# A change to a kernel

A Trainium2 kernel in raw Bass. Each change is traced through the code before it is run; then its result is given, and at the end why.

## The inputs

The reference program's inputs, by name, type and shape:

~~~text
x: float32 [3125, 256]
src: int32 [50000]
dst: int32 [50000]
L0_gnn_weight: float32 [256, 256]
L0_gnn_bias: float32 [256]
L1_gnn_W_conv: float32 [256, 128]
L1_gnn_b_conv: float32 [128]
L1_gnn_W_lin: float32 [128, 64]
L1_gnn_b_lin: float32 [64]
L1_gnn_W_dec1: float32 [64, 128]
L1_gnn_b_dec1: float32 [128]
L1_gnn_W_dec2: float32 [128, 256]
L1_gnn_b_dec2: float32 [256]
L2_gnn_W1: float32 [256, 256]
L2_gnn_b1: float32 [256]
L2_gnn_W2: float32 [256, 256]
L2_gnn_b2: float32 [256]
L2_gnn_a: float32 [1]
L3_gnn_W_gc: float32 [256, 256]
L3_gnn_b_gc: float32 [256]
L3_gnn_W_res: float32 [256, 256]
L3_gnn_b_res: float32 [256]
L3_gnn_Wg: float32 [256, 64]
L3_gnn_bg: float32 [64]
L3_gnn_w1: float32 [64, 256, 512]
L3_gnn_b1: float32 [64, 512]
L3_gnn_w2: float32 [64, 512, 256]
L3_gnn_b2: float32 [64, 256]
L3_gnn_gamma: float32 [256]
L3_gnn_beta: float32 [256]
~~~

## The kernel

This version passes the check below. Parts that the changes do not touch are left out, as marked.

~~~python
from contextlib import ExitStack
import concourse.bass as bass
from concourse import mybir
ALU = mybir.AluOpType
ACT = mybir.ActivationFunctionType
AX = mybir.AxisListType
F32 = mybir.dt.float32
F32R = mybir.dt.float32r
BF16 = mybir.dt.bfloat16
F16 = mybir.dt.float16
I32 = mybir.dt.int32
U32 = mybir.dt.uint32
U8 = mybir.dt.uint8
P = 128
TOP = 2
# ... lines 16 to 18 left out
RING = 4
class Steps:
    def __init__(self, eng, sem, per_tile=0):
        self.eng, self.sem, self.per_tile, self.base, self.n = eng, sem, per_tile, 0, 0
    def tile(self, i):
        assert self.n in (0, self.per_tile), (self.n, self.per_tile)
        self.base, self.n = i * self.per_tile, 0
    def done(self, ins):
        self.n += 1
        ins.then_inc(self.sem, 1)
        self.eng.wait_ge(self.sem, self.base + self.n)
def gnn_program(nc, A, out):
    x, src, dst = A["x"], A["src"], A["dst"]
    N, F = x.shape
    E = src.shape[0]
    T = (N + P - 1) // P
    NP = T * P
    LAST = N - (T - 1) * P
    EC = (E + P - 1) // P
    EG = (EC + P - 1) // P
    HC = A["L1_gnn_W_conv"].shape[1]
    HL = A["L1_gnn_W_lin"].shape[1]
    NE, _, H = A["L3_gnn_w1"].shape
# ... lines 42 to 44 left out
    BANK = 512
    NB = (NP + BANK - 1) // BANK
    TPB = BANK // P
    FIELDS, BITS = 6, 3
    FW = 528
    UNROLL = 4
# ... lines 51 to 65 stand in the diff
    a_rev = nc.dram_tensor("counts_dst_on_rows", (T, P, T * P), F32, kind="Internal").ap()
    a_fwd2 = nc.dram_tensor("rests_src_on_rows", (T, P, T * P), F32, kind="Internal").ap()
    a_rev2 = nc.dram_tensor("rests_dst_on_rows", (T, P, T * P), F32, kind="Internal").ap()
    xbuf = nc.dram_tensor("expert_rows_in", (TRASH + TOP * NP, F), F32, kind="Internal").ap()
    ybuf = nc.dram_tensor("expert_rows_out", (YCH * P, F), F32, kind="Internal").ap()
    with ExitStack() as ctx:
        def sb(name, shape, dt=F32):
            return ctx.enter_context(nc.sbuf_tensor(name, shape, dt))
        sems = {}
        def S(name):
            if name not in sems:
                sems[name] = ctx.enter_context(nc.semaphore(name))
            return sems[name]
        X = sb("X", [P, T, F])
        blk = [sb(f"blk{n}", [P, T * P], F32R) for n in range(2)]
# ... lines 81 to 104 left out
        ndst = sb("ndst", [P, T])
        dis = sb("dis", [P, T])
# ... lines 107 to 113 stand in the diff
        G2 = sb("G2", [P, F])
        V = sb("V", [P, F])
# ... lines 116 to 140 left out
        def view(buf, at, n, dt):
            w = 2 if dt in (F32, I32, U32) else 1
            v = buf[:, at:at + n * w]
            return (v if dt == BF16 else v.bitcast(dt)), at + n * w
# ... lines 145 to 151 stand in the diff
        band_rows = [rg(f"band_rows{n}", [P, NP], F32R) for n in range(2)]
        band_cols = [blk[1], rblk]
        outdeg_by = rg("outdeg_by", [P, T, T])
        at = 0
        iota_f, at = view(xsb, at, FW, F16)
        iota_p, at = view(xsb, at, P, F16)
        src_rows_i, at = view(xsb, at, EG * P, I32)
        dst_rows_i, at = view(xsb, at, EG * P, I32)
        src_rows, at = view(xsb, at, EG * P, F32)
        dst_rows, at = view(xsb, at, EG * P, F32)
        chunk_lo, at = view(xsb, at, EG * 32, F32)
        chunk_hi, at = view(xsb, at, EG * 32, F32)
        chunk_id, at = view(xsb, at, EG * P, F32)
        in_band, at = view(xsb, at, EG * P, F32)
# ... lines 166 to 185 stand in the diff
        one_s = one_s.rearrange("p (b s) -> p b s", b=UNROLL)
        one_d, at = view(xsa, at, UNROLL * P, BF16)
        one_d = one_d.rearrange("p (b s) -> p b s", b=UNROLL)
        assert at <= UNROLL * (FW + 2 + P)
# ... lines 190 to 192 left out
        XSb = xsb_scope.enter_context(nc.sbuf_tensor("xsb", [P, T, PARTS, F], F32R))
# ... lines 194 to 198 left out
        mw = over.enter_context(nc.sbuf_tensor("expert_weights", [P, T * PARTS * F * 2], BF16))
        over.close()
        def cut(buf, at, shape, dt=F32):
# ... lines 202 to 208 left out
        at = 0
        top_val, at = cut(mx, at, (T, TOP))
        top_idx, at = cut(mx, at, (T, TOP), U32)
        idxf, at = cut(mx, at, (T, TOP))
        gap, at = cut(mx, at, (T,))
        OH1, at = cut(mx, at, (T, NE))
        chosen, at = cut(mx, at, (T, NE), BF16)
        before_tile, at = cut(mx, at, (T + 1, NE), BF16)
        rk, at = cut(mx, at, (TOP, T))
        slot, at = cut(mx, at, (TOP, T))
        keep, at = cut(mx, at, (TOP, T))
        ecnt, at = cut(mx, at, (NE,))
        eint, at = cut(mx, at, (NE,), I32)
        eincl, at = cut(mx, at, (NE,))
        ebase, at = cut(mx, at, (NE,))
        ecol, at = cut(mx, at, (2,))
        assert at <= 10240
        w1s, w2s, xin, xTs, hTs, yout, b2s, ring = ([] for _ in range(8))
        for base, lot, room in ((mw, ((w1s, (KF, H), RING), (w2s, (HT, F), RING)), T * PARTS * F * 2),
                                (mx, ((xin, (F,), RING), (yout, (F,), RING), (b2s, (F,), RING), (xTs, (F,), 2),
                                      (hTs, (HT, P), 2)), 10240)):
# ... lines 230 to 239 left out
        for n in range(4):
            v, _ = cut(mw, 2 * n * TOP * F, (TOP, F))
            ring.append(v)
        at = 8 * TOP * F
        SQ, at = cut(mw, at, (T, F))
        out_stats, at = cut(mw, at, (T, 6))
        out_mv, at = cut(mw, at, (T, 2))
        out_r, at = cut(mw, at, (T,))
        bn_r, at = cut(mw, at, (KF,))
        assert at <= T * PARTS * F * 2
        psum = ctx.enter_context(nc.psum_tensor("psum", [P, 8, BANK], F32))
# ... lines 251 to 257 left out
        def digit(n):
            return digits[:, n % 2, :].bitcast(U8).rearrange("p (c b) -> p c b", b=4)[:, :, n // 2]
        def of_field(v, n):
            return v[:, n * FW:(n + 1) * FW]
# ... lines 262 to 267 stand in the diff
        SIGNALS = {
            "scaled": ["l0", "h2b"], "part0": ["split", "l0", "l1", "h1a", "h1b", "h2a", "h2b"],
            "summed": ["l0", "l1", "h1a", "h1b", "h2a", "h2b", "l3"],
            "g_turned": ["l0", "l1", "h1b", "l3"], "pre": ["l0", "l1", "l3"], "x_turned": ["l0", "l1", "l3"],
# ... lines 272 to 275 left out
        SIGNALS["part1"] = SIGNALS["part0"]
        SIGNALS["sum_read"] = SIGNALS["low"] = SIGNALS["summed"]
        SIGNALS["gT"], SIGNALS["xT"] = SIGNALS["g_turned"], SIGNALS["x_turned"]
# ... lines 279 to 286 stand in the diff
            pass
        def tiles(e, body):
            pipeline(e, [(0, body)])
        def pipeline(e, stages, whole=None):
            depth = max(lag for lag, _ in stages)
            def turn(it, par, known):
                todo = [(lambda f=f, lag=lag: f(it(lag), (par + lag) % 2)) for lag, f in stages
                        if not known or 0 <= it(lag) < T]
                if whole is None:
                    for f in todo:
                        f()
                else:
                    whole(it, par, todo, known)
            pairs = (T - depth) // 2
            for n in range(depth):
                turn(lambda lag, n=n: n - lag, n % 2, True)
            with e.Fori(0, pairs) as j:
                for u in range(2):
                    turn(lambda lag, u=u: 2 * j + (depth + u - lag), (depth + u) % 2, False)
            for n in range(depth + 2 * pairs, T + depth):
                turn(lambda lag, n=n: n - lag, n % 2, True)
        def sync_moe(e):
            def expert_of(c):
                return e.value_load(etab[0:1, bass.ds(c, 1)], min_val=0, max_val=NE - 1)
            def load_rows(c, n):
                e.dma_start(xin[n], xbuf[bass.ds(c * P, P), :]).then_inc(S(f"rows_in{n}"), 16)
# ... lines 313 to 316 left out
                e.dma_start(w2s[n], A["L3_gnn_w2"][bass.ds(ex, 1), :, :].rearrange("a (k p) f -> p (a k) f", p=P))\
                    .then_inc(S(f"w2_in{n}"), 16)
# ... lines 319 to 325 stand in the diff
                load_w1(ex, c)
# ... lines 327 to 346 left out
            carry_wait(e)
# ... lines 348 to 350 left out
            for g in range(T // SPLIT):
                e.wait_ge(S("out_made"), (g + 1) * SPLIT)
                lo, hi = g * SPLIT, min((g + 1) * SPLIT, T - 1)
# ... lines 354 to 358 left out
        def pe_moe(e):
            for h in range(HT):
                mm = e.transpose(psum[:, 5, h * NE:(h + 1) * NE], b1rows[:, h * P:(h + 1) * P], identF[0:NE, 0:NE])
# ... lines 362 to 364 left out
            for q in range(-(-T // tpb)):
                lo, hi = q * tpb, min(T, (q + 1) * tpb)
# ... lines 367 to 615 left out
        def _(e):
# ... lines 617 to 630 left out
            e.sem_inc(S("edges_loaded"), 1)
# ... lines 632 to 648 left out
            load(col["a"][:, :], A["L2_gnn_a"].rearrange("(p a) -> p a", a=1).to_broadcast([P, 1]))
            def zero_rows(buf, c, n):
# ... lines 651 to 663 stand in the diff
            def store_cols(i, par):
                e.wait_ge(S("band_turned"), TURNS * (i + 1) + 1)
                e.dma_start(a_fwd[bass.ds(i, 1), :, :].rearrange("a p c -> p (a c)"), band_cols[par][:, :].bitcast(F32))\
                    .then_inc(S(f"cols_stored_{par}"), 16)
            pipeline(e, [(1, store_rows), (2, store_cols)])
# ... lines 669 to 675 stand in the diff
            with e.If(is_heavy > 0):
                with e.Fori(0, T) as b:
# ... lines 678 to 683 left out
                            .then_inc(S("rest_stored"), 16)
# ... lines 685 to 717 stand in the diff
            phase_end(e, "load")
            e.wait_ge(S("rows_float"), 2)
            e.wait_ge(S("ident_set"), 1)
            for g in range(EG):
                e.transpose(psum[:, 0, g * P:(g + 1) * P], src_rows[:, g * P:(g + 1) * P], identF[:, :])
                mm = e.transpose(psum[:, 1, g * P:(g + 1) * P], dst_rows[:, g * P:(g + 1) * P], identF[:, :])
            mm.then_inc(S("edges_turned"), 1)
            e.wait_ge(S("chunk_ends"), 2)
            for g in range(EG):
                e.matmul(psum[0:32, 2, g * P:(g + 1) * P], chunk_lo[:, g * 32:(g + 1) * 32], identF[:, :],
                         start=True, stop=True)
                mm = e.matmul(psum[0:32, 3, g * P:(g + 1) * P], chunk_hi[:, g * 32:(g + 1) * 32], identF[:, :],
                              start=True, stop=True)
            mm.then_inc(S("chunk_rows"), 1)
            e.wait_ge(S("band_cols_ready"), 2)
            for k in range(2):
# ... lines 734 to 743 stand in the diff
                        for q in range(2)]
                for o, lo, hi in cuts:
                    e.matmul(o, zrow[:, 0:P], zrow[:, 0:hi - lo], start=True, stop=True)
                def groups(lo, hi):
                    with e.Fori(lo, hi) as g:
                        for u in range(UNROLL):
                            if u == 0:
                                e.wait_ge(S("targets_ready"), g + 1)
                            e.wait_ge(S("sources_ready"), UNROLL * g + u + 1)
                            for o, lo, hi in cuts:
                                mm = e.matmul(o, one_d[:, u, :], one_s[:, u, lo:hi], start=False, stop=True,
                                              skip_group_check=True)
                            mm.then_inc(S("onehots_used"), 1)
                groups(before, middle)
                if side:
                    side()
                groups(middle, upto)
                e.matmul(psum[:, 2 * par + 1, BANK - 1:BANK], zrow[:, 0:P], zrow[:, 0:1], start=True, stop=True)\
                    .then_inc(S("band_summed"), 1)
# ... lines 763 to 769 stand in the diff
                        for k, t in enumerate(tiles_):
                            o = k % 3 * TURNED
                            mm = e.matmul(psum[:, s + k // 3, o:o + TURNED], band_rows[par][:, t * P:(t + 1) * P],
                                          identR[:, :], start=True, stop=True)
                        mm.then_inc(S("band_transposed"), 1)
                return do
# ... lines 776 to 789 stand in the diff
            phase_end(e, "checked")
# ... lines 791 to 798 stand in the diff
                        w = min(BANK, NP - q * BANK)
                        e.matmul(psum[:, q, 0:w], zrow[:, 0:P], zrow[:, 0:w], start=True, stop=True)
                    with e.Fori(UNROLL * before, UNROLL * upto) as k:
                        e.wait_ge(S("wide_ready"), (FIELDS + 1) * (k + 1))
                        for q in range(NB):
                            w = min(BANK, FIELDS * FW - q * BANK)
                            mm = e.matmul(psum[:, q, 0:w], one_d[:, 0, :], wide_s[:, q * BANK:q * BANK + w],
                                          start=False, stop=True, skip_group_check=True)
                        mm.then_inc(S("wide_used"), 1)
# ... lines 808 to 810 left out
                    for n in range(2):
                        for r in range(ROUNDS):
                            e.wait_ge(S("rest_turned"), 2 * ROUNDS * b + ROUNDS * n + r)
                            for t in range(r * ROUND, min(T, (r + 1) * ROUND)):
# ... lines 815 to 818 left out
                                mm = e.matmul(psum[:, 0, o:o + TURNED], v, identR[:, :], start=True, stop=True)
                            mm.then_inc(S("rest_transposed"), 1)
            phase_end(e, "rests")
# ... lines 822 to 828 stand in the diff
                        e.wait_ge(S("tile_sum_read"), past(ph, "sum_read") + i - 1)
# ... lines 830 to 837 stand in the diff
                                carry_wait(e)
                                for k2 in range(T):
                                    rest = e.matmul(o, rblk[:, k2 * P:(k2 + 1) * P], XS[:, k2, :, 0:Fw],
# ... lines 841 to 844 left out
                    if own:
                        mm = e.matmul(o, identR[:, 0:P],
                                      XS[:, bass.ds(i, 1), :, 0:Fw].rearrange("p a s f -> p (a s) f"),
                                      start=False, stop=True)
                    mm.then_inc(S("tile_summed"), 1)
# ... lines 850 to 857 left out
            def turn(ph, need, sig, o, a, nt):
                def step(i, par):
                    e.wait_ge(S("tile_" + need), past(ph, need) + i + 1)
                    v = a[par] if isinstance(a, list) else a
                    for k in range(nt):
                        mm = e.transpose(o[:, k * P:(k + 1) * P], v[:, k * P:(k + 1) * P], identF[:, :])
                    mm.then_inc(S("tile_" + sig), 1)
                return step
            def dense(ph, need, sig, o, pairs):
                def step(i, par):
# ... lines 868 to 874 left out
                    for n_, (l, r) in enumerate(pairs):
                        mm = e.matmul(v, l, r, start=(n_ == 0), stop=(n_ == len(pairs) - 1))
# ... lines 877 to 906 left out
        def _(e):
# ... lines 908 to 910 left out
            def read_words(b, par):
                e.wait_ge(S("band_summed"), b + 1)
                if not (isinstance(b, int) and b < 2):
                    e.wait_ge(S("digits_cut"), 2 * (b - 1))
# ... lines 915 to 917 left out
            def out_rounds(lo, hi):
                def do(b, par):
                    if lo == 0:
                        e.wait_ge(S(f"cols_stored_{par}"), 8 * (b - par))
                    for r in range(lo, hi):
                        e.wait_ge(S("band_transposed"), TURNS * b + r + 1)
                        s, tiles_ = turned_tiles(par, r)
                        n, banks = min(len(tiles_), 3), -(-len(tiles_) // 3)
                        turned = psum[:, s:s + banks, 0:n * TURNED].rearrange("p g (t c) -> p g t c", c=TURNED)
                        e.activation(outdeg_by[:, bass.ds(b, 1), r * TURN:r * TURN + n * banks]
                                     .rearrange("p a (g t) -> p (a g) t", t=n), turned[:, :, :, P], ACT.Copy)
                        e.activation(band_cols[par][:, r * TURN * P:(r * TURN + n * banks) * P]
# ... lines 930 to 936 stand in the diff
            with e.If(is_heavy > 0):
                with e.Fori(0, T) as b:
                    e.wait_ge(S("rest_stored"), 64 * b)
                    e.wait_ge(S("wide_summed"), b + 1)
                    e.activation(band_rows[0][:, :], psf[:, 0:NP], ACT.Copy).then_inc(S("plane0_made"), 1)
                    for n in range(2):
                        for r in range(ROUNDS):
                            w = min(T, (r + 1) * ROUND) - r * ROUND
                            e.wait_ge(S("rest_transposed"), 2 * ROUNDS * b + ROUNDS * n + r + 1)
                            e.activation(band_cols[n][:, r * ROUND * P:(r * ROUND + w) * P]
                                         .rearrange("p (t c) -> p t c", c=P),
                                         psum[:, 0, 0:w * TURNED].rearrange("p (t c) -> p t c", c=TURNED)[:, :, 0:P],
                                         ACT.Copy).then_inc(S("rest_turned"), 1)
                    e.activation(outdeg_by[:, bass.ds(b, 1), :].rearrange("p a t -> p (a t)"),
                                 psum[:, 7, 0:2 * T].rearrange("p (t two) -> p t two", two=2)[:, :, 0],
                                 ACT.Copy).then_inc(S("rest_degrees"), 1)
# ... lines 953 to 955 left out
            def split_a(ph, need, a, XS, w):
                def do(i, par):
                    e.wait_ge(S("tile_" + need), past(ph, need) + i + 1)
                    e.activation(XS[:, bass.ds(i, 1), 0, 0:w].rearrange("p a f -> p (a f)"), pick(a, par), ACT.Copy)\
                        .then_inc(S("tile_part0"), 1)
                return do
            def low(ph, w, scale):
                def do(i, par):
                    e.wait_ge(S("tile_summed"), past(ph, "summed") + i + 1)
                    e.wait_ge(S("tile_sum_read"), past(ph, "sum_read") + i)
                    e.activation(Lo[:, 0:w], agg[par][:, w:2 * w], ACT.Copy, scale=scale[:, bass.ds(i, 1)])\
                        .then_inc(S("tile_low"), 1)
                return 1, do
            def copy(ph, need, sig, o, a, func=ACT.Copy, **kw):
                def do(i, par):
                    e.wait_ge(S("tile_" + need), past(ph, need) + i + 1)
                    e.activation(o, pick(a, par), func, **kw).then_inc(S("tile_" + sig), 1)
# ... lines 973 to 1002 left out
        def _(e):
# ... lines 1004 to 1024 left out
            ends = scr1[:, 0:2 * EG]
# ... lines 1026 to 1028 left out
            e.tensor_copy(chunk_lo.rearrange("p (g b) -> p g b", g=EG),
                          ends[:, 0:EG].unsqueeze(2).to_broadcast([P, EG, 32])).then_inc(S("chunk_ends"), 1)
            e.tensor_copy(chunk_hi.rearrange("p (g b) -> p g b", g=EG),
                          ends[:, EG:2 * EG].unsqueeze(2).to_broadcast([P, EG, 32])).then_inc(S("chunk_ends"), 1)
# ... lines 1033 to 1039 left out
            st.done(e.scalar_tensor_tensor(scol, fcol, float(-FW), srccol, ALU.mult, ALU.add))
            st.done(e.tensor_scalar(icol, icol, 1, None, ALU.bitwise_and))
            st.done(e.scalar_tensor_tensor(icol, fcol, 4.0, icol, ALU.mult, ALU.subtract))
# ... lines 1043 to 1048 stand in the diff
            B = slice(0, 32)
            st.done(e.tensor_scalar(in_band[B, :], psum[B, 2, :], bandcol[B, 3:4], None, ALU.is_le))
# ... lines 1051 to 1064 left out
            br = bandrow[0:1, :]
            st.done(e.tensor_copy(br[:, 0:64], psum[0:1, 4, 0:64]))
            st.done(e.tensor_tensor(scr1[0:1, 0:32], br[:, 32:64], br[:, 0:32], ALU.subtract))
            groups = words[0][0:1, 0:32]
            st.done(e.tensor_scalar(groups, scr1[0:1, 0:32], float(UNROLL - 1), None, ALU.add))
# ... lines 1070 to 1134 stand in the diff
                st.done(e.tensor_reduce(outdeg[:, :], outdeg_by[:, :, :].rearrange("p b t -> p t b"), AX.X, ALU.add))
            sum_outdeg()
            st.done(e.tensor_reduce(totals[:, 0:1], outdeg[:, :], AX.X, ALU.add))
            st.done(e.tensor_reduce(totals[:, 1:2], indeg[:, :], AX.X, ALU.add))
            e.sem_inc(S("degrees_summed"), 1)
            e.wait_ge(S("edges_summed"), 1)
            st.done(e.tensor_copy(totals[:, :], psum[:, 0, 0:2]))
            st.done(e.tensor_tensor(heavy[0:1, 0:1], totals[0:1, 0:1], totals[0:1, 1:2], ALU.is_lt))
            phase_end(e, "checked")
# ... lines 1144 to 1150 stand in the diff
                    e.wait_ge(S("plane1_made"), b + 1)
            phase_end(e, "rests")
# ... lines 1153 to 1158 left out
            e.sem_inc(S("degrees_read"), 1)
# ... lines 1160 to 1165 left out
            def split_v(ph, a, XS, w, i):
                e.wait_ge(S("tile_part0"), past(ph, "part0") + i + 1)
                e.tensor_tensor(XS[:, bass.ds(i, 1), 1, 0:w].rearrange("p a f -> p (a f)"), a,
                                XS[:, bass.ds(i, 1), 0, 0:w].rearrange("p a f -> p (a f)").bitcast(F32),
                                ALU.subtract).then_inc(S("tile_part1"), 1)
            def read_sum(ph, i, par, w, scale, o=None):
                e.wait_ge(S("tile_low"), past(ph, "low") + i + 1)
                e.scalar_tensor_tensor((G if o is None else o)[:, 0:w], agg[par][:, 0:w], tcol(scale, i), Lo[:, 0:w],
                                       ALU.mult, ALU.add).then_inc(S("tile_sum_read"), 1)
# ... lines 1175 to 1203 left out
                st0.done(e.tensor_tensor(V[:, :], pD[par], bc["l0"][:, :], ALU.add))
# ... lines 1205 to 1264 left out
            def l3_x4(i, par):
                e.wait_ge(S("tile_pre"), past("l3", "pre") + i + 1)
                e.wait_ge(S("tile_x4_kept"), past("l3", "x4_kept") + i)
                e.tensor_tensor(V[:, :], pD[0], bc["gc"][:, :], ALU.add).then_inc(S("tile_x4_made"), 1)
            def l3_top(i, par):
                st4.tile(i)
                e.wait_ge(S("tile_logits"), past("l3", "logits") + i + 1)
                st4.done(e.tensor_tensor(U[:, 0:NE], pD2[par][:, 0:NE], bgb[:, :], ALU.add))
                carry_wait(e)
                st4.done(e.max(max8[:, :], U[:, 0:NE]))
                carry_wait(e)
# ... lines 1276 to 1278 left out
                e.wait_ge(S("tile_top"), past("l3", "top") + i + 1)
# ... lines 1280 to 1282 left out
        def _(e):
            e.memset(identF[:, :], 0.0).then_inc(S("pool_cleared"), 1)
            e.wait_ge(S("pool_cleared"), 1)
            e.affine_select(out=identF[:, :], in_=identF[:, :], compare_op=ALU.not_equal, fill=1.0, base=0,
                            pattern=[[-1, P]], channel_multiplier=1).then_inc(S("ident_set"), 1)
            e.iota(iota_f, [[1, FW]], base=0, channel_multiplier=0, allow_small_or_imprecise_dtypes=True)\
                .then_inc(S("iotas_set"), 1)
            e.iota(iota_p, [[1, P]], base=0, channel_multiplier=0, allow_small_or_imprecise_dtypes=True)\
                .then_inc(S("iotas_set"), 1)
            e.iota(chunk_id, [[1, EG * P]], base=0, channel_multiplier=0, allow_small_or_imprecise_dtypes=True)\
# ... lines 1293 to 1299 stand in the diff
            e.memset(valid[:, :], 1.0).then_inc(S("masks_set"), 1)
            e.wait_ge(S("masks_set"), 3)
            e.affine_select(out=triB[:, :], in_=triB[:, :], compare_op=ALU.is_gt, fill=0.0, base=0,
                            pattern=[[1, P]], channel_multiplier=-1).then_inc(S("masks_set"), 1)
            e.affine_select(out=vmask[:, :], in_=vmask[:, :], compare_op=ALU.is_ge, fill=0.0, base=LAST - 1,
                            pattern=[[0, P]], channel_multiplier=-1).then_inc(S("masks_set"), 1)
            e.affine_select(out=valid[:, :], in_=valid[:, :], compare_op=ALU.is_ge, fill=0.0, base=N - 1,
                            pattern=[[-P, T]], channel_multiplier=-1).then_inc(S("masks_set"), 1)
            e.iota(iota_e[:, :], [[1, NE]], base=0, channel_multiplier=0, allow_small_or_imprecise_dtypes=True)\
                .then_inc(S("masks_set"), 1)
            e.iota(trash[:, :, :], [[NP, TOP], [P, T]], base=TRASH, channel_multiplier=1,
                   allow_small_or_imprecise_dtypes=True).then_inc(S("masks_set"), 1)
# ... lines 1312 to 1314 left out
            e.wait_ge(S("masks_set"), 9)
            phase_end(e, "load")
# ... lines 1317 to 1329 stand in the diff
                e.tensor_copy(indeg[:, bass.ds(b, 1)], words[par][:, FW:FW + 1]).then_inc(S("degree_kept"), 1)
                if not (isinstance(b, int) and b < 2):
# ... lines 1332 to 1344 stand in the diff
            for n in (nsrc, ndst, dis):
# ... lines 1346 to 1349 left out
            def norm_tile(ph, lag):
                def body(i, par):
                    e.wait_ge(S("tile_moments"), past(ph, "moments") + i + 1)
                    carry_wait(e)
# ... lines 1354 to 1362 left out
            norm_tile("l0", 2)
            norm_tile("l1", 3)
# ... lines 1365 to 1367 left out
            norm_tile("h2b", 1)
            def l3_own(i, par):
                e.wait_ge(S("tile_x_turned"), past("l3", "x_turned") + i)
# ... lines 1371 to 1397 left out
~~~

## The check

Each version is built for the chip and then run in the instruction-level simulator with its race detector on. The run must end, and the outputs must be finite and agree with the reference within bounds. A version can fail by a data race, a semaphore race, a deadlock, NaN or inf, wrong values, a read of memory that it has not written, or a refusal by the build. The simulator fills memory that was never written with NaN and refuses most reads of bytes that still belong to an earlier tile. The race detector takes semaphore waits and drains, with what follows from them, as order. Queue order serves between TensorE's matmuls and transposes, except in the row-tile case below; on another engine it does not order a compute instruction's write after an earlier compute instruction's read, whatever the distance. It also counts as data races, when nothing orders them, two engines on one PSUM bank and 32-partition quadrant, reads included; two matmuls from different row tiles of one tiling mode into one bank and quadrant; and two Pool instructions in which different Q7 cores both read or both write the same 16 partitions, the cores being counted from each operand's start partition. A wait on an engine's compute instruction covers its earlier compute instructions. Most reads of SBUF or PSUM bytes last written under another tensor's name are refused, padding included.

## Change 1, to the kernel above

~~~diff
--- before.py
+++ after.py
@@ -51,15 +51,15 @@
     TURN = 6
     TURNS = -(-T // TURN)
     SPLIT = 5
+    CUT = (T + 1) // 2 * P
     ROUND = 3
     TURNED = P + 2
     ROUNDS = -(-T // ROUND)
     MAXCH = TOP * N // P + NE
     MAXCH = -(-MAXCH // RING) * RING
-    ZROWS = 12
-    NCH = -(-(MAXCH + RING) // ZROWS) * ZROWS
-    YROWS = -(-NCH // (3 * (T // 2 - 1)))
-    YCH = YROWS * 3 * (T // 2 - 1)
+    ZROWS = -(-(MAXCH + RING) // (T - 3))
+    NCH = MAXCH + RING
+    YCH = ZROWS * (T - 3)
     TRASH = NCH * P
     assert FIELDS * FW >= N and FW == 16 * 33 and T % 2 == 1 and T % SPLIT == 0 and NCH <= P and F == 256 and HC == P
     a_fwd = nc.dram_tensor("counts_src_on_rows", (T, P, T * P), F32, kind="Internal").ap()
@@ -107,7 +107,7 @@
         dinv = sb("dinv", [P, T])
         binv = sb("binv", [P, T])
         mhalf = sb("mhalf", [P, T])
-        tab = sb("tab", [1, 4, 32], I32)
+        tab = sb("tab", [1, 32], I32)
         heavy = sb("heavy", [1, 1], I32)
         totals = sb("totals", [P, 2])
         G = sb("G", [P, F])
@@ -145,7 +145,7 @@
         region = ExitStack()
         def rg(name, shape, dt=F32):
             return region.enter_context(nc.sbuf_tensor(name, shape, dt))
-        xsb = rg("counts_scratch", [P, 19200], BF16)
+        xsb = rg("counts_scratch", [P, 20480], BF16)
         xsa = rg("onehots", [P, UNROLL * (FW + 2 + P)], BF16)
         digits = rg("digits", [P, 2, FW], I32)
         wide_s = rg("wide_onehots", [P, FIELDS * FW], BF16)
@@ -166,20 +166,18 @@
         scr1, at = view(xsb, at, EG * P, F32)
         bandcol, at = view(xsb, at, 8, F32)
         bandrow, at = view(xsb, at, 5 * 32, F32)
-        band_at, at = view(xsb, at, 32, F32)
         dcol, at = view(xsb, at, EG * P, F32)
         scol, at = view(xsb, at, EG * P, F32)
         fcol, at = view(xsb, at, EG * P, F32)
         srccol, at = view(xsb, at, EG * P, F32)
         icol, at = view(xsb, at, EG * P, I32)
-        pairs_d = [None, None]
-        for n in range(2):
-            v, at = view(xsb, at, 2 * EG * P, F16)
-            pairs_d[n] = v.rearrange("p (c two) -> p c two", two=2)
+        v, at = view(xsb, at, 2 * EG * P, F16)
+        pairs_d = v.rearrange("p (c two) -> p c two", two=2)
+        nodes, at = view(xsb, at, NP, F16)
         words = [None, None]
         for n in range(2):
             words[n], at = view(xsb, at, FW + 2, I32)
-        assert at <= 19200
+        assert at <= 20480
         wcol = src_rows
         one_w = FW + 2
         one_s, at = view(xsa, 0, UNROLL * one_w, BF16)
@@ -262,6 +260,11 @@
         def turned_tiles(b_par, r):
             s = 4 + 2 * ((TURNS * b_par + r) % 2)
             return s, range(r * TURN, min(T, (r + 1) * TURN))
+        def groups_of(e, b):
+            v = e.value_load(tab[0:1, bass.ds(b, 1)], min_val=0, max_val=(1 << 30) - 1)
+            many = (v >> 9) & 127
+            before = e.snap(v >> 16)
+            return e.snap(v & 511), before, e.snap(before + (many >> 1)), e.snap(before + many)
         def phase_end(e, name):
             e.drain().then_inc(S("phases_ended"), 1)
             e.wait_ge(S("phases_ended"), 5 * (PHASES.index(name) + 1))
@@ -279,8 +282,11 @@
         SIGNALS["moments"] = SIGNALS["eps"] = SIGNALS["rstd"] = SIGNALS["x_kept"] = SIGNALS["normed"]
         def past(ph, name):
             return T * SIGNALS[name].index(ph)
-        def past_blocks(ph, par):
-            return (T // 2 + (1 - par)) * SIGNALS["summed"].index(ph)
+        def block_of(ph, par):
+            return (SIGNALS["summed"].index(ph) + par) % 2
+        def block_loads(ph, i, par):
+            return 8 * (past(ph, "summed") + i - block_of(ph, par)) + 16
+        HALVES = ((0, CUT), (CUT, NP))
         def carry_wait(e):
             e.sem_inc(S("waits_carried"), 1)
         def nothing(i, par):
@@ -319,7 +325,6 @@
             def load_b2(ex, n):
                 e.dma_start(b2s[n], A["L3_gnn_b2"][bass.ds(ex, 1), :].to_broadcast([P, F]))\
                     .then_inc(S(f"b2_in{n}"), 16)
-            e.wait_ge(S("rows_zeroed"), 16 * (NCH // ZROWS + YCH // YROWS))
             e.wait_ge(S("experts_known"), 1)
             for c in range(RING):
                 ex = expert_of(c)
@@ -651,13 +656,12 @@
                 e.dma_start(buf[bass.ds(c * P, n * P), :].rearrange("(p k) f -> p k f", p=P),
                             zrow[:, :].bitcast(F32).unsqueeze(1).to_broadcast([P, n, F]))\
                     .then_inc(S("rows_zeroed"), 16)
-            with e.Fori(0, NCH // ZROWS) as g:
-                zero_rows(xbuf, g * ZROWS, ZROWS)
             phase_end(e, "load")
             phase_end(e, "table")
             e.wait_ge(ld, n[0])
             def store_rows(i, par):
-                e.wait_ge(S("digits_cast"), FIELDS * (i + 1))
+                for half in ("lower_cast", "upper_cast"):
+                    e.wait_ge(S(half), FIELDS // 2 * (i + 1))
                 e.dma_start(a_rev[:, :, bass.ds(i * P, P)].rearrange("s p c -> p s c"),
                             band_rows[par][:, :].bitcast(F32).rearrange("p (s c) -> p s c", c=P))\
                     .then_inc(S(f"rows_stored_{par}"), 16)
@@ -669,7 +673,6 @@
             for par in range(2):
                 e.wait_ge(S(f"rows_stored_{par}"), 16 * (T // 2 + 1 - par))
                 e.wait_ge(S(f"cols_stored_{par}"), 16 * (T // 2 + 1 - par))
-            e.wait_ge(S("rows_zeroed"), 16 * (NCH // ZROWS))
             phase_end(e, "counts")
             phase_end(e, "checked")
             is_heavy = e.value_load(heavy[0:1, 0:1], min_val=0, max_val=1)
@@ -685,33 +688,44 @@
                 e.wait_ge(S("rest_stored"), 64 * T)
             phase_end(e, "rests")
             phase_end(e, "split")
-            def blocks(ph, mat, mat2):
-                def load_block(i, par):
-                    e.dma_start(blk[par][:, :].bitcast(F32), mat[bass.ds(i, 1), :, :].rearrange("a p c -> p (a c)"))\
-                        .then_inc(S(f"block_in{par}"), 16)
+            def blocks(ph, mat, mat2, after=None):
+                def load_half(ph, mat, i, par, h):
+                    n, (lo, hi) = block_of(ph, par), HALVES[h]
+                    e.dma_start(blk[n][:, lo:hi].bitcast(F32), mat[bass.ds(i, 1), :, lo:hi].rearrange("a p c -> p (a c)"))\
+                        .then_inc(S(f"block_in{n}{h}"), 16)
+                def load_rest(ph, mat2, i):
                     with e.If(is_heavy > 0):
                         e.wait_ge(S("rest_used"), past(ph, "summed") + i)
                         e.dma_start(rblk[:, :].bitcast(F32), mat2[bass.ds(i, 1), :, :].rearrange("a p c -> p (a c)"))\
                             .then_inc(S("rest_in"), 16)
-                load_block(0, 0)
-                load_block(1, 1)
+                def load_block(ph, mat, i, par, used=None):
+                    for h in range(2):
+                        if used is not None:
+                            e.wait_ge(S(("half_used", "tile_summed")[h]), used)
+                        load_half(ph, mat, i, par, h)
+                for i in range(2):
+                    if ph == "l0":
+                        load_block(ph, mat, i, i)
+                for i in range(2):
+                    load_rest(ph, mat2, i)
                 with e.Fori(1, T // 2) as j:
-                    if ph in ("h1a", "h2a", "h2b"):
-                        third = ("h1a", "h2a", "h2b").index(ph)
-                        zero_rows(ybuf, (third * (T // 2 - 1) + j - 1) * YROWS, YROWS)
                     for par in range(2):
-                        e.wait_ge(S("tile_summed"), past(ph, "summed") + 2 * j + par - 1)
-                        load_block(2 * j + par, par)
-                e.wait_ge(S("tile_summed"), past(ph, "summed") + T - 2)
-                load_block(T - 1, 0)
+                        if ph in ("l0", "l3"):
+                            zero_rows(xbuf if ph == "l0" else ybuf, (2 * j + par - 2) * ZROWS, ZROWS)
+                        load_block(ph, mat, 2 * j + par, par, past(ph, "summed") + 2 * j + par - 1)
+                        load_rest(ph, mat2, 2 * j + par)
+                load_block(ph, mat, T - 1, 0, past(ph, "summed") + T - 2)
+                load_rest(ph, mat2, T - 1)
+                if after is not None:
+                    for i in range(2):
+                        load_block(*after[:2], i, i, past(ph, "summed") + T - 1 + i)
                 phase_end(e, ph)
-            blocks("l0", a_fwd, a_fwd2)
-            blocks("l1", a_fwd, a_fwd2)
-            blocks("h1a", a_fwd, a_fwd2)
-            blocks("h1b", a_rev, a_rev2)
-            blocks("h2a", a_fwd, a_fwd2)
-            blocks("h2b", a_rev, a_rev2)
-            blocks("l3", a_fwd, a_fwd2)
+            turns_of = [("l0", a_fwd, a_fwd2), ("l1", a_fwd, a_fwd2), ("h1a", a_fwd, a_fwd2), ("h1b", a_rev, a_rev2),
+                        ("h2a", a_fwd, a_fwd2), ("h2b", a_rev, a_rev2), ("l3", a_fwd, a_fwd2), None]
+            for this, after in zip(turns_of, turns_of[1:]):
+                blocks(*this, after)
+            e.wait_ge(S("rows_zeroed"), 2 * 16 * (T - 3))
+            carry_wait(e)
             sync_moe(e)
         @block.tensor
         def _(e):
@@ -734,10 +748,8 @@
                 mm = e.transpose(psum[0:1, 4, k * 32:(k + 1) * 32], bandcol[0:32, k:k + 1], identF[0:32, 0:32])
             mm.then_inc(S("band_rows_up"), 1)
             phase_end(e, "table")
-            def chunks(b, par, side):
-                before = e.value_load(tab[0:1, 1, bass.ds(b, 1)], min_val=0, max_val=T * EC)
-                middle = e.value_load(tab[0:1, 3, bass.ds(b, 1)], min_val=0, max_val=T * EC)
-                upto = e.value_load(tab[0:1, 2, bass.ds(b, 1)], min_val=1, max_val=T * EC)
+            def chunks(b, par, ends, side):
+                _, before, middle, upto = ends
                 if not (isinstance(b, int) and b < 2):
                     e.wait_ge(S("words_read"), b - 1)
                 cuts = [(psum[:, 2 * par + q, 0:min(BANK, FW + 1 - q * BANK)], q * BANK, min(FW + 1, (q + 1) * BANK))
@@ -763,7 +775,8 @@
             def turn_rounds(lo, hi):
                 def do(b, par):
                     if lo == 0:
-                        e.wait_ge(S("digits_cast"), FIELDS * (b + 1))
+                        for half in ("lower_cast", "upper_cast"):
+                            e.wait_ge(S(half), FIELDS // 2 * (b + 1))
                     for r in range(lo, hi):
                         e.wait_ge(S("band_turned"), TURNS * b + r)
                         s, tiles_ = turned_tiles(par, r)
@@ -776,14 +789,18 @@
             def band(it, par, side, known):
                 if side:
                     side[0]()
-                if known and it(0) >= T:
+                ends = None if known and it(0) >= T else groups_of(e, it(0))
+                if side:
+                    side[1]()
+                if ends is None:
                     if side:
-                        side[1]()
+                        side[2]()
                 else:
-                    chunks(it(0), par, side[1] if side else None)
+                    chunks(it(0), par, ends, side[2] if side else None)
                 if side:
-                    side[2]()
-            pipeline(e, [(2, turn_rounds(0, 2)), (2, turn_rounds(2, 4)), (2, turn_rounds(4, TURNS))], band)
+                    side[3]()
+            pipeline(e, [(2, turn_rounds(0, 1)), (2, turn_rounds(1, 2)), (2, turn_rounds(2, 4)),
+                         (2, turn_rounds(4, TURNS))], band)
             phase_end(e, "counts")
             e.wait_ge(S("degrees_summed"), 1)
             e.matmul(psum[:, 0, 0:2], ones[:, :], totals[:, :], start=True, stop=True).then_inc(S("edges_summed"), 1)
@@ -791,8 +808,7 @@
             is_heavy = e.value_load(heavy[0:1, 0:1], min_val=0, max_val=1)
             with e.If(is_heavy > 0):
                 with e.Fori(0, T) as b:
-                    before = e.value_load(tab[0:1, 1, bass.ds(b, 1)], min_val=0, max_val=T * EC)
-                    upto = e.value_load(tab[0:1, 2, bass.ds(b, 1)], min_val=1, max_val=T * EC)
+                    _, before, _, upto = groups_of(e, b)
                     e.wait_ge(S("rest_turned"), 2 * ROUNDS * b)
                     e.wait_ge(S("rest_degrees"), b)
                     for q in range(NB):
@@ -822,7 +838,8 @@
             phase_end(e, "split")
             def aggregate(ph, XS, Fw, own, steps):
                 def add(i, par, side):
-                    e.wait_ge(S(f"block_in{par}"), 16 * past_blocks(ph, par) + 8 * (i - par) + 16)
+                    n = block_of(ph, par)
+                    e.wait_ge(S(f"block_in{n}0"), block_loads(ph, i, par))
                     if isinstance(i, int) and i < 2:
                         pass
                     else:
@@ -830,8 +847,12 @@
                     o = agg[par][:, 0:PARTS * Fw]
                     gap = min(8, (T - 1) // max(len(side), 1))
                     for k in range(T):
-                        mm = e.matmul(o, blk[par][:, k * P:(k + 1) * P], XS[:, k, :, 0:Fw],
+                        if k * P == CUT:
+                            e.wait_ge(S(f"block_in{n}1"), block_loads(ph, i, par))
+                        mm = e.matmul(o, blk[n][:, k * P:(k + 1) * P], XS[:, k, :, 0:Fw],
                                       start=(k == 0), stop=(k == T - 1 and not own))
+                        if (k + 1) * P == CUT:
+                            mm.then_inc(S("half_used"), 1)
                         if k == 0:
                             with e.If(is_heavy > 0):
                                 e.wait_ge(S("rest_in"), 16 * past(ph, "summed") + 16 * i + 16)
@@ -930,7 +951,16 @@
                                      .rearrange("p (g t c) -> p g t c", t=n, c=P), turned[:, :, :, 0:P], ACT.Copy)\
                             .then_inc(S("band_turned"), 1)
                 return do
-            pipeline(e, [(1, read_words), (2, out_rounds(0, TURNS)), (3, nothing)])
+            def cast_upper(b, par):
+                if not (isinstance(b, int) and b < 2):
+                    e.wait_ge(S("band_transposed"), TURNS * (b - 1))
+                e.wait_ge(S(f"rows_stored_{par}"), 8 * (b - par))
+                e.wait_ge(S("digits_cut"), 2 * b + 2)
+                for n in (1, 3, 5):
+                    e.activation(of_field(band_rows[par], n), digit(n), ACT.Copy, scale=0.5 ** BITS)\
+                        .then_inc(S("upper_cast"), 1)
+            pipeline(e, [(1, read_words), (2, out_rounds(0, 2)), (2, out_rounds(2, 4)), (1, cast_upper),
+                         (2, out_rounds(4, TURNS)), (3, nothing)])
             phase_end(e, "counts")
             phase_end(e, "checked")
             is_heavy = e.value_load(heavy[0:1, 0:1], min_val=0, max_val=1)
@@ -1043,6 +1073,7 @@
             st.done(e.tensor_scalar(icol, icol, 127.0, None, ALU.add))
             st.done(e.tensor_scalar(wcol.bitcast(I32), icol, 23, None, ALU.arith_shift_left))
             st.done(e.tensor_copy(dcol, psum[:, 1, 0:EG * P]))
+            st.done(e.tensor_scalar(pairs_d, dcol.unsqueeze(2).to_broadcast([P, EG * P, 2]), float(-(NP // 2)), None, ALU.add))
             e.wait_ge(S("chunk_rows"), 1)
             e.wait_ge(S("iotas_set"), 5)
             e.wait_ge(S("chunk_ends"), 2)
@@ -1070,65 +1101,57 @@
             st.done(e.tensor_scalar(groups, groups, UNROLL.bit_length() - 1, None, ALU.arith_shift_right))
             st.done(e.tensor_scalar(groups, groups, 2.0, None, ALU.max))
             st.done(e.tensor_copy(scr1[0:1, 0:32], groups))
-            st.done(e.memset(br[:, 128:160], 1.0))
-            st.done(e.tensor_tensor_scan(br[:, 64:96], br[:, 128:160], scr1[0:1, 0:32], 0.0, ALU.mult, ALU.add))
-            st.done(e.tensor_tensor(br[:, 32:64], br[:, 64:96], scr1[0:1, 0:32], ALU.subtract))
-            st.done(e.tensor_scalar(groups, groups, 1, None, ALU.arith_shift_right))
-            st.done(e.tensor_copy(scr1[0:1, 0:32], groups))
-            st.done(e.tensor_tensor(br[:, 96:128], br[:, 32:64], scr1[0:1, 0:32], ALU.add))
+            st.done(e.memset(br[:, 96:128], 1.0))
             st.done(e.memset(one_s[:, :, FW:FW + 1], 1.0))
-            st.done(e.tensor_copy(tab[:, :, :].rearrange("a k b -> a (k b)"), br[:, 0:128]))
+            st.done(e.scalar_tensor_tensor(br[:, 0:32], scr1[0:1, 0:32], 512.0, br[:, 0:32], ALU.mult, ALU.add))
+            st.done(e.tensor_copy(groups, br[:, 32:64]))
+            st.done(e.tensor_scalar(groups, groups, 16, None, ALU.arith_shift_left))
+            st.done(e.tensor_copy(tab[:, :], br[:, 0:32]))
+            st.done(e.tensor_tensor(tab[:, :], tab[:, :], groups, ALU.bitwise_or))
             phase_end(e, "table")
-            def chunk_loop(b, many, lo, hi):
-                first = e.value_load(tab[0:1, 0, bass.ds(b, 1)], min_val=0, max_val=EC - 1)
-                before = e.value_load(tab[0:1, 1, bass.ds(b, 1)], min_val=0, max_val=T * EC)
-                ends = {n: e.value_load(tab[0:1, n, bass.ds(b, 1)], min_val=(n == 2), max_val=T * EC)
-                        for n in (lo, hi) if n != 1}
-                ends[1] = before
+            def chunk_loop(b, many, ends, lo, hi):
+                first, before = ends[0], ends[1]
                 with e.Fori(ends[lo], ends[hi]) as g:
                     def chunk(u):
                         return nc.s_assert_within(first + UNROLL * (g - before) + u, 0, EC + 2 * UNROLL - 2,
                                                   skip_runtime_bounds_check_because="g runs from before to upto")
                     many(b, g, chunk)
-                return ends[hi]
             lanes = [P, UNROLL, P // 2, 2]
-            def packed(targets):
-                def do(b, g, chunk):
-                    for u in range(UNROLL):
-                        c = chunk(u)
-                        e.wait_ge(S("onehots_used"), UNROLL * g + u + 1)
-                        e.tensor_scalar(one_s[:, u, 0:FW], iota_f, scol[:, bass.ds(c, 1)], wcol[:, bass.ds(c, 1)],
-                                        ALU.is_equal, ALU.mult).then_inc(S("sources_ready"), 1)
-                        if u == 0:
-                            e.wait_ge(S("onehots_used"), UNROLL * g + UNROLL)
-                            e.tensor_tensor(one_d[:, :, :].rearrange("p u (d two) -> p u d two", two=2),
-                                            iota_p.rearrange("p (d two) -> p d two", two=2).unsqueeze(1)
-                                            .to_broadcast(lanes),
-                                            targets[:, bass.ds(c, UNROLL), :].unsqueeze(2).to_broadcast(lanes),
-                                            ALU.is_equal).then_inc(S("targets_ready"), 1)
-                return do
+            def packed(b, g, chunk):
+                for u in range(UNROLL):
+                    c = chunk(u)
+                    e.wait_ge(S("onehots_used"), UNROLL * g + u + 1)
+                    e.tensor_scalar(one_s[:, u, 0:FW], iota_f, scol[:, bass.ds(c, 1)], wcol[:, bass.ds(c, 1)],
+                                    ALU.is_equal, ALU.mult).then_inc(S("sources_ready"), 1)
+                    if u == 0:
+                        e.wait_ge(S("onehots_used"), UNROLL * g + UNROLL)
+                        e.tensor_tensor(one_d[:, :, :].rearrange("p u (d two) -> p u d two", two=2),
+                                        nodes[:, bass.ds(b * P, P)].rearrange("p (d two) -> p d two", two=2).unsqueeze(1)
+                                        .to_broadcast(lanes),
+                                        pairs_d[:, bass.ds(c, UNROLL), :].unsqueeze(2).to_broadcast(lanes),
+                                        ALU.is_equal).then_inc(S("targets_ready"), 1)
             def wide(b, g, chunk):
                 for u in range(UNROLL):
                     c = chunk(u)
                     e.wait_ge(S("wide_used"), UNROLL * g + u)
-                    e.tensor_scalar(one_d[:, 0, :], iota_p, band_at[:, bass.ds(b, 1)], dcol[:, bass.ds(c, 1)],
+                    e.tensor_scalar(one_d[:, 0, :], nodes[:, bass.ds(b * P, P)], float(NP // 2), dcol[:, bass.ds(c, 1)],
                                     ALU.add, ALU.is_equal).then_inc(S("wide_ready"), 1)
                     for n in range(FIELDS):
                         e.tensor_scalar(of_field(wide_s, n), iota_f, float(n * FW), srccol[:, bass.ds(c, 1)],
                                         ALU.add, ALU.is_equal).then_inc(S("wide_ready"), 1)
+            ends = [None]
             def first_half(b, par):
-                e.wait_ge(S("targets_made"), b + 1)
-                chunk_loop(b, packed(pairs_d[par]), 1, 3)
+                ends[0] = groups_of(e, b)
+                chunk_loop(b, packed, ends[0], 1, 2)
             def cut(b, par):
                 e.wait_ge(S("words_read"), b + 1)
                 if not (isinstance(b, int) and b < 1):
-                    e.wait_ge(S("digits_cast"), FIELDS * b)
+                    for half in ("lower_cast", "upper_cast"):
+                        e.wait_ge(S(half), FIELDS // 2 * b)
                 for n, mask in enumerate((0x070707, 0x383838)):
                     e.tensor_scalar(digits[:, n, :], words[par][:, 0:FW], mask, None, ALU.bitwise_and)                        .then_inc(S("digits_cut"), 1)
             def second_half(b, par):
-                done = chunk_loop(b, packed(pairs_d[par]), 3, 2)
-                e.wait_ge(S("targets_ready"), done)
-                e.sem_inc(S("band_built"), 1)
+                chunk_loop(b, packed, ends[0], 2, 3)
             pipeline(e, [(0, first_half), (1, cut), (0, second_half), (2, nothing)])
             phase_end(e, "counts")
             def sum_outdeg():
@@ -1144,7 +1167,7 @@
             is_heavy = e.value_load(heavy[0:1, 0:1], min_val=0, max_val=1)
             with e.If(is_heavy > 0):
                 with e.Fori(0, T) as b:
-                    chunk_loop(b, wide, 1, 2)
+                    chunk_loop(b, wide, groups_of(e, b), 1, 3)
                     e.wait_ge(S("plane0_made"), b + 1)
                     e.tensor_tensor(band_rows[1][:, :], psum[:, :, :].rearrange("p b c -> p (b c)")[:, 0:NP],
                                     band_rows[0][:, :].bitcast(F32), ALU.subtract).then_inc(S("plane1_made"), 1)
@@ -1293,7 +1316,7 @@
                 .then_inc(S("iotas_set"), 1)
             e.iota(bandcol[:, 2:4], [[P - 1, 2]], base=0, channel_multiplier=P,
                    allow_small_or_imprecise_dtypes=True).then_inc(S("iotas_set"), 1)
-            e.iota(band_at, [[P, 32]], base=0, channel_multiplier=0, allow_small_or_imprecise_dtypes=True)\
+            e.iota(nodes, [[1, NP]], base=-(NP // 2), channel_multiplier=0, allow_small_or_imprecise_dtypes=True)\
                 .then_inc(S("iotas_set"), 1)
             for m in (triB, vmask):
                 e.memset(m[:, :], 1.0).then_inc(S("masks_set"), 1)
@@ -1317,13 +1340,6 @@
             phase_end(e, "table")
             e.sem_inc(S("onehots_used"), UNROLL)
             e.sem_inc(S("band_turned"), 1)
-            def targets(b, par):
-                if not (isinstance(b, int) and b < 2):
-                    e.wait_ge(S("band_built"), b - 1)
-                    carry_wait(e)
-                both = [P, EG * P, 2]
-                e.tensor_tensor(pairs_d[par], dcol.unsqueeze(2).to_broadcast(both),
-                                band_at[:, bass.ds(b, 1)].unsqueeze(2).to_broadcast(both), ALU.subtract)                    .then_inc(S("targets_made"), 1)
             def cast(b, par):
                 e.wait_ge(S("words_read"), b + 1)
                 carry_wait(e)
@@ -1332,13 +1348,11 @@
                     e.wait_ge(S("band_transposed"), TURNS * (b - 1))
                 e.wait_ge(S(f"rows_stored_{par}"), 8 * (b - par))
                 carry_wait(e)
-                for n in (0, 2, 4, 1, 3, 5):
-                    if n < 2:
-                        e.wait_ge(S("digits_cut"), 2 * b + 1 + n)
-                        carry_wait(e)
-                    o = of_field(band_rows[par], n)
-                    (e.tensor_scalar(o, digit(n), 0.5 ** BITS, None, ALU.mult) if n % 2 else e.tensor_copy(o, digit(n)))                        .then_inc(S("digits_cast"), 1)
-            pipeline(e, [(0, targets), (2, cast), (4, nothing)])
+                e.wait_ge(S("digits_cut"), 2 * b + 1)
+                carry_wait(e)
+                for n in (0, 2, 4):
+                    e.tensor_copy(of_field(band_rows[par], n), digit(n)).then_inc(S("lower_cast"), 1)
+            pipeline(e, [(1, cast), (3, nothing)])
             phase_end(e, "counts")
             phase_end(e, "checked")
             phase_end(e, "rests")
~~~

### Trace

1. Hunks in order.
   - Constants: CUT is added, and ZROWS, NCH and YCH are recomputed.
   - `tab` shrinks from [1,4,32] to [1,32].
   - `xsb` grows to 20480. `band_at` goes, `pairs_d` becomes a single view, and `nodes` arrives.
   - `groups_of` unpacks one packed word per band.
   - `past_blocks` is replaced by `block_of`, `block_loads` and HALVES.
   - Sync: the `rows_zeroed` waits move, block loads are halved and prefetched over the phase ends, and the zeroing moves into l0 and l3.
   - PE: `groups_of` ends, four turn stages, `half_used`, and two waits per block.
   - ACT: `cast_upper` takes fields 1, 3 and 5.
   - DVE: `pairs_d` is made once, the table is built anew, and `packed` reads `nodes`.
   - Pool: `targets` is removed and `cast` keeps fields 0, 2 and 4.

2. Sizes. `FIELDS * FW` = 3168 must reach N, and T must be odd and a multiple of 5. The largest fit is T=25 (NP=3200, CUT=1664, T-3=22). A chunk row must fit one bank, so EG is at most 4. With EG=4 the `xsb` views are: 656 + 4096 + 512 + 2048 + 1024 + 16 + 320 + 5120 + 1024 + 3200 + 2120 = 20136, under 20480. `nodes` spans -1600 to 1599, exact in fp16. The views fit.

3. Does the block numbering hold over phases? Tile i of phase p is global tile g = 25p+i, and g%2 = (p+i)%2 = `block_of`. Loads of that buffer up to g number (g-n)/2+1, so the count is 8(g-n)+16, which is `block_loads`. For p=1, i=0: g=25, n=1, count 208 = 13 loads (tiles 1, 3, ..., 25). Correct.

4. Reuse of a half. Loading tile g needs tile g-2 finished with it, so the count must be g-1. In the loop `used` is past+2j+par-1 = g-1. In the prefetch it is past+T-1+i, again g-1. Half 0 waits on `half_used`, incremented at k=12 once per tile; half 1 waits on `tile_summed`. PE waits for `block_in{n}1` at k=13, since 13*128=1664. The two halves are disjoint bytes. These lines close it.

5. Zeroing range. The index 2j+par-2 runs from 0 to 21 for j=1..11, so 22 DMAs are issued per buffer. `YCH` is exactly ZROWS*22. On `xbuf` the surplus runs into the trash rows, of which there are TOP*NP = 6400, more than the excess of under 22 blocks. In bounds.

6. Who orders the zeroing of `xbuf` before the scatter into it? The old wait stood before the "counts" phase end. The new one, `e.wait_ge(S("rows_zeroed"), 2 * 16 * (T - 3))`, comes on sync after l3. The scatter and its waits are in left-out lines, so this stays open; it lies late in the run in any case.

7. The cast split. `cast` waits for `digits_cut` 2b+1 and writes fields 0, 2 and 4, whose bytes come from `digits[:, 0]`. `cast_upper` waits for 2b+2 and reads `digits[:, 1]`. `cut` of b waits for both casts at 3b before overwriting, and `store_rows` waits for both at 3(i+1). Both casts wait for `band_transposed` at TURNS*(b-1), with TURNS=5, before rewriting `band_rows[par]`. Values agree: digit times 2^-3 for odd fields, as before.

8. ACT stage order. At a turn, out_rounds(0,4) of band b-2 precedes `cast_upper` of b-1, whose wait is for transposes of band b-3. PE made those a turn earlier, and `cast_upper` waits for nothing from PE's current turn. No cycle there.

9. The packed table. `groups_of` takes first = v&511, many = (v>>9)&127 and before = v>>16. Users need `before` to be the running total of groups over earlier bands: PE waits `targets_ready` >= g+1 and `sources_ready` >= 4g+u+1, and both semaphores climb by one per group and one per chunk from the start of the run. Is `before` still that sum?

10. Lines traced on `br`. `br[:, 0:64]` is copied from bank 4. `scr1 = br[32:64] - br[0:32]` is the number of chunks, so 0:32 is the first chunk and 32:64 the end chunk. `groups` becomes max((count+3)>>2, 2) and is copied to `scr1`. The old code then ran `tensor_tensor_scan(br[:, 64:96], ...)` and put the exclusive sum in `br[:, 32:64]` by the subtract. Both lines are deleted.

11. The new code sets `br[:, 96:128]` to 1.0, which nothing reads afterwards. It then forms scr1*512+br[0:32], runs `tensor_copy(groups, br[:, 32:64])`, shifts by 16 and ORs. No line between rewrites `br[:, 32:64]`. So `before` is the end chunk of the band, not a running group count.

12. Band 0 by hand with an assumed first=0 and end=16. Count 16 gives many=4, and the word decodes to before=16, middle=18, upto=20. The correct value is 0. DVE `first_half(0)` starts at g=16 with `e.wait_ge(S("onehots_used"), UNROLL * g + u + 1)`, a wait for 65. Pool's `e.sem_inc(S("onehots_used"), UNROLL)` has given 4. Other increments come only from PE's matmuls.

13. PE, same band: `e.wait_ge(S("targets_ready"), g + 1)` waits for 17 while the semaphore is 0. DVE raises it only after its own wait. Each waits on the other.

14. Could a small end value escape? With end=1, g starts at 1 and DVE waits for 5 against 4, which also never comes. Only end=0 for band 0 gets past. That band has 2 groups (floor of 2), leaving 4+8=12. The next band would have to end at exactly chunk 2 to match, and its successor at chunk 4. A table of rising chunk ends grows by about four times the groups, so a mismatch follows at once.

15. Does anything earlier fail? The `tab` operations are 32-bit and stay in SBUF, and count*512+first is below 2^24. `pairs_d` is written after `dcol`, with a wait by `st.done`. Pool writes `nodes` before the "load" phase end. Nothing found.

16. Ranking. The missing prefix sum stops DVE and PE at the first group of band 0 on every schedule. The open question on `xbuf` comes only after all the layers. Forecast: the counting phase never advances and the run hangs.

Verdict before the run: it deadlocks (chance of passing: 3 in 100).

### Result

The version deadlocked.

~~~text
DeadlockException: Deadlock detected!
simulate(): machine quiescent with 6 timeline(s) still parked — deadlock:
  Core 0: PE waits for DVE, DVE waits for PE.
  The program has branches, so an instruction said to be still to come may never run.
  Core 0: PE is stuck at I-9933 (FusedRegOps, just before kernel.py:766): targets_ready (Sem152) is 0 and must be >= 82. DVE I-6046 (TensorTensor, kernel.py:1128) would add 1, but comes 6 instructions after I-6024, where DVE is stuck; 9 more instructions would add to it.
  Core 0: DVE is stuck at I-6024 (RegisterAlu, just before kernel.py:1124): onehots_used (Sem154) is 4 and must be >= 325. PE I-1237 (Matmult, kernel.py:766) would add 1, but comes 2 instructions after I-9933, where PE is stuck; 39 more instructions would add to it.
  Core 0: ACT is stuck at I-4642 (Activation, kernel.py:937): band_summed (Sem155) is 0 and must be >= 1. PE I-1305 (Matmult, kernel.py:773) would add 1, but comes 35 instructions after I-9933, where PE is stuck; 4 more instructions would add to it.
  Core 0: SP is stuck at I-94 (EventSemaphore, just before kernel.py:665): lower_cast (Sem104) is 0 and must be >= 3. PL I-9061 (TensorCopy, kernel.py:1354) would add 1, but comes 4 instructions after I-9055, where PL is stuck; 14 more instructions would add to it.
  Core 0: PL is stuck at I-9055 (EventSemaphore, just before kernel.py:1346): words_read (Sem157) is 0 and must be >= 1. ACT I-4642 (Activation, kernel.py:937) would add 1, but ACT is stuck at it; 4 more instructions would add to it.
~~~

## Trying a fix

Steps 10 to 13 found it: band 0 begins at its end chunk, 81, not 0. PE's `targets_ready` wait is 81 + 1 = 82; DVE's `onehots_used` wait is 4 * 81 + 1 = 325, against Pool's 4. The exclusive sum must return before packing.

~~~diff
--- before.py
+++ after.py
@@ -1103,4 +1103,6 @@
             st.done(e.tensor_copy(scr1[0:1, 0:32], groups))
             st.done(e.memset(br[:, 96:128], 1.0))
+            st.done(e.tensor_tensor_scan(br[:, 64:96], br[:, 96:128], scr1[0:1, 0:32], 0.0, ALU.mult, ALU.add))
+            st.done(e.tensor_tensor(br[:, 32:64], br[:, 64:96], scr1[0:1, 0:32], ALU.subtract))
             st.done(e.memset(one_s[:, :, FW:FW + 1], 1.0))
             st.done(e.scalar_tensor_tensor(br[:, 0:32], scr1[0:1, 0:32], 512.0, br[:, 0:32], ALU.mult, ALU.add))
~~~

The scan uses the ones in `br[:, 96:128]`, and the subtraction makes band 0 start at 0 and each later band where its predecessor ended. Both results fit inside `bandrow`'s 160 columns, and `st.done` orders each step. `scr1` still holds the group counts for packing. The remaining risk is a fault that the deadlock hid, chiefly the order of the moved `xbuf` zeroing before the scatter; that rests on left-out lines. Chance of passing: 85 in 100.

The patched version passed the check.

The run confirms the cure and the whole version under the check, though the patched version was not run on a chip. The two lines restore the exclusive sum in `br[:, 32:64]` and add no order beyond their own `st.done` waits; the packed table and single `pairs_d` stay. The moved `xbuf` zeroing, which the forecast left to unprinted lines, passed here but was not tested alone.

## Why change 1 failed

The deciding rule comes from the code: `targets_ready` and `sources_ready` climb from the start of the run, so `g` must be a running group number that starts at 0 in band 0. Before the change, the scan and the subtract supplied it to both engines. A chip would hang as well (not run). The Trainium skill's "Debugging Trainium Hangs" names unsatisfiable semaphore waits as a usual cause.

The trace in hindsight. Step 8 overstates one point: `cast_upper` waits for nothing from PE's current turn directly, but its `digits_cut` wait is met by `cut`, which DVE runs after `first_half` of the newer band, and that can wait on `onehots_used` from PE's current turn. Its conclusion of no cycle stands, since the patched version keeps this order and ends. Step 14's claim that the ends grow by about four times the groups presumes chunk ranges that hardly overlap, which the printed lines do not show; nothing rests on it, since the message gives band 0 an end chunk of 81, not 0. Steps 9 to 11 decided the case, and steps 12 and 13 gave the exact pair of waits, with an end chunk of 16 that was marked as assumed. Step 6 rested on left-out lines. The deadlock does not reach that place, but the patched version keeps the same `rows_zeroed` wait and passes the check.

To carry over. When several table rows are packed into one word, trace each packed field back to its last write and compare it with what the decoder needs. For a loop bound that also feeds semaphore waits, compute the first band's wait against the starting count.
